# Linear-attention block, top-two mixture of eight experts and gated MLP

A Trainium2 kernel in raw Bass, and a series of changes to it. Each change is traced through the code, then its result is given.

The kernel handles 4,096 tokens of 128 channels as eight chunks of 512 (`NC`, `CH`), and the expert work as 36 pairs of 128-slot tiles (`PAIRS`). Each engine has its own instruction queue inside `nc.Block()`; the compute queues walk one common list, `STEPS`, and SyncE issues most of the bulk loads and stores. SBUF buffers such as `work` and `moe` are carved into small rings indexed by `c % 2`, `r % 2`, `r % WB` or `r % XB`, and the eight PSUM banks are shared between phases under several names. Order between engines comes from named semaphores: a producer raises a count with `then_inc`, and a consumer waits for the count that stands for its chunk or pair. The final stage multiplies the MLP result by the SiLU of the expert mixture, adds `x`, and stores each chunk from one of two `o_rows` slots.

## The inputs

The reference program's inputs, by name, type and shape:

~~~text
L0_attn_x: float32 [2, 2048, 128]
L0_attn_cpe1_w: float32 [128, 1, 3]
L0_attn_cpe1_b: float32 [128]
L0_attn_norm1_g: float32 [128]
L0_attn_norm1_b: float32 [128]
L0_attn_in_w: float32 [128, 128]
L0_attn_in_b: float32 [128]
L0_attn_actp_w: float32 [128, 128]
L0_attn_actp_b: float32 [128]
L0_attn_dwc_w: float32 [128, 1, 3]
L0_attn_dwc_b: float32 [128]
L0_attn_qk_w: float32 [128, 256]
L0_attn_qk_b: float32 [256]
L0_attn_lepe_w: float32 [128, 1, 3]
L0_attn_lepe_b: float32 [128]
L0_attn_out_w: float32 [128, 128]
L0_attn_out_b: float32 [128]
L0_attn_cpe2_w: float32 [128, 1, 3]
L0_attn_cpe2_b: float32 [128]
L0_attn_norm2_g: float32 [128]
L0_attn_norm2_b: float32 [128]
L0_attn_fc1_w: float32 [128, 512]
L0_attn_fc1_b: float32 [512]
L0_attn_fc2_w: float32 [512, 128]
L0_attn_fc2_b: float32 [128]
L0_ffn_Wg: float32 [8, 128]
L0_ffn_W1: float32 [8, 256, 128]
L0_ffn_W2: float32 [8, 256, 128]
L0_ffn_W3: float32 [8, 128, 256]
~~~

## The kernel

This version passes the check below. Parts that the changes do not touch are left out, as marked.

~~~python
from contextlib import ExitStack
import numpy as np
import concourse.bass as bass
from concourse import mybir
F32 = mybir.dt.float32
BF16 = mybir.dt.bfloat16
I32 = mybir.dt.int32
ALU = mybir.AluOpType
ACT = mybir.ActivationFunctionType
AX = mybir.AxisListType
P = 128
BATCH, SEQ, C = 2, 2048, 128
HEADS = 16
HD = C // HEADS
HID = 4 * C
E = 8
EH = 2 * C
N = BATCH * SEQ
NT = N // P
CH = 512
TPC = CH // P
PADDED = SEQ + 2
EPS = 1e-5
Z_EPS = 1e-6
SLOT_TILES = 2 * NT + E
SLOTS = SLOT_TILES * P
ZT = 9
ROW = C + 2
NOWHERE = 1 << 20
NC = N // CH
PER = SEQ // CH
NG = NC // 2
PAIRS = SLOT_TILES // 2
XB, WB = 5, 3
A_ORDER = ("aS.0 aS.1 aN.0 aN.1 aT.0 aT.1 aS.2 aN.2 aN.3 aT.2 aT.3 aL.0 aL.1 aS.3 aN.4 aN.5 aT.4 aT.5 aL.2 aL.3 aG.0 "
           "bA.0 bA.1 aN.6 aN.7 aT.6 aT.7 aL.4 aL.5 aL.6 aL.7 aG.1 bA.2 bA.3 R").split()
B_ORDER = ("bV.0 bT.0 bT.1 bV.1 bS.0 bT.2 bT.3 K3 bN.0 bK.0 bS.1 bK.1 R2 bN.1 bP.0 bA.4 bA.5 bP.1 bK.2 bV.2 bK.3 "
# ... lines 38 to 40 left out
C_ORDER = ("cA.4 cA.5 cV.2 cA.6 cA.7 cV.3 dA.0 dA.1 cS.4 cS.5 cS.6 cS.7 dG.0 dG.1 dG.2 dG.3 dV.0 dN.0 cQ.4 cK.4 dT.0 "
           "cQ.5 cK.5 dO.0 dN.1 cT.4 cKV.4 dT.1 cQ.6 cK.6 dO.1 dA.2 dA.3 cT.5 cKV.5 dV.1 dN.2 cQ.7 cK.7 dT.2 cT.6 "
           "cKV.6 dO.2 dN.3 cT.7 cKV.7 dT.3 cE.1 dO.3").split()
D_ORDER = ("dA.4 dA.5 dG.4 dG.5 dV.2 dN.4 eA.0 eA.1 dT.4 eV.0 dO.4 dN.5 eT.0 eT.1 dT.5 eS.0 dO.5 dG.6 dG.7 eN.0 dA.6 dA.7 "
# ... lines 45 to 66 left out
def spread(some, among):
    order, at = [], 0
    for i, step in enumerate(among):
        order.append(step)
        upto = (i + 1) * len(some) // len(among)
        order += some[at:upto]
        at = upto
    return order
ORDER = [step.split(".") for step in A_ORDER + B_ORDER + C_ORDER + spread(D_ORDER, moe_order()) + mlp_order()]
STEPS = [(step[0], *map(int, step[1:])) for step in ORDER]
VEC = {}
# ... lines 78 to 83 left out
NVEC = _c
WCOL = {}
# ... lines 86 to 90 left out
NWCOL = _c
KCOL = {}
_c = 0
for _name, _w in (("ident", P), ("headblock", P), ("rope", P), ("rope_t", P), ("headmask", HEADS),
                  ("before", P), ("tile_before", 2 * NT * E), ("same_expert", 2 * E), ("prefer", E),
                  ("expert_before", E * E), ("slot_tile", SLOT_TILES)):
    if _name == "before":
        NSTAY = _c
    KCOL[_name] = (_c, _w)
    _c += _w
NKCOL = _c
def shape_constants():
    k = np.zeros((P, NKCOL), np.float32)
    def put(name, a):
        at, w = KCOL[name]
        k[:, at:at + w] = a
# ... lines 107 to 130 left out
def build(nc, x, vecs, row_biases, weights, w12, w3, consts, result_rows, out):
    with ExitStack() as ctx:
        def sb(name, shape, dt=F32):
            return ctx.enter_context(nc.sbuf_tensor(name, shape, dt))
        slot_x = nc.dram_tensor("slot_x", [SLOTS, ROW], F32).ap()
        y_tok = nc.dram_tensor("y_tok", [2 * N, C], F32).ap()
# ... lines 137 to 154 left out
        row_b = sb("row_b", [P, 2 * C])
        kb1, fc2_b = row_b[:, 0:C], row_b[:, C:2 * C]
        qb1 = sb("qb1", [P, 1])
        kb_hi, kb_mid = (sb(n, [3, C], BF16) for n in ("kb_hi", "kb_mid"))
        kb3 = sb("kb3", [3, C], BF16)
        minus_one = sb("minus_one", [P, 1])
        neg_half = sb("neg_half", [P, 2 * TPC])
        mark = sb("mark", [P, 1])
        def carve(name, *sizes):
            whole, at = sb(name, [P, sum(sizes)]), 0
            for size in sizes:
                yield whole[:, at:at + size]
                at += size
        def twice(a):
            return [a[:, i * CH:(i + 1) * CH] for i in range(2)]
        norm_b, aff_b, e_q, e_k, k_tok, lepe, v_tok = carve("work", *[2 * CH] * 6, 2 * TPC * (C + 1))
        norm_b, aff_b, e_q, e_k, k_tok, lepe = map(twice, (norm_b, aff_b, e_q, e_k, k_tok, lepe))
        v_tok = v_tok.rearrange("p (s k n) -> p s k n", s=2, k=TPC)
        att, prod, norm_e = norm_b, aff_b, e_k
        kb_rest, kb_rest2, kb_sel, kb_sel2 = (lepe[1][0:3, i * C:(i + 1) * C] for i in range(4))
        moe = sb("moe", [P, XB * 2 * ROW + WB * 4 * EH + 2 * 2 * P + 2 * CH + 2 * CH + XB * 2 * C])
        at = 0
        xs = moe[:, at:at + XB * 2 * ROW].rearrange("p (r u c) -> p r u c", r=XB, u=2)
        at += XB * 2 * ROW
        w12b = moe[:, at:at + WB * 4 * EH].rearrange("p (r u n) -> p r u n", r=WB, u=2)
        at += WB * 4 * EH
        xs_t = moe[:, at:at + 2 * 2 * P].rearrange("p (r n) -> p r n", r=2)
        at += 2 * 2 * P
        s1 = moe[:, at:at + 2 * CH].rearrange("p (r n) -> p r n", r=2)
        at += 2 * CH
        gg_t = moe[:, at:at + 2 * CH].rearrange("p (r n) -> p r n", r=2)
        at += 2 * CH
        ys = moe[:, at:at + XB * 2 * C].rearrange("p (r u c) -> p r u c", r=XB, u=2)
        te = NT * E
# ... lines 189 to 191 left out
        kon_r = moe[:, 8 * te:8 * te + NKCOL - NSTAY]
        stats = sb("stats", [P, 2, 2 * TPC, 6])
        msum, mdif, vsum, mean, mdif2, vsum2, var_e, rstd, dev = (
            sb(n, [P, 2, 2 * TPC]) for n in ("msum", "mdif", "vsum", "mean", "mdif2", "vsum2", "var_e", "rstd", "dev"))
# ... lines 196 to 222 left out
        bank = [ctx.enter_context(nc.psum_tensor(f"bank{i}", [P, 512], F32)) for i in range(8)]
        T_B = [bank[0], bank[1], bank[5], bank[6]]
        K_B, IN_B, GATE_B = bank[2], bank[3], bank[4]
        Q_C, K_C, KV_C = bank[5], bank[6], bank[7]
        NUM_D, OUT_D = bank[0], bank[1]
        H1_M, H2_M, XY_M = bank[3], bank[4], bank[2]
        T_E, K_E = bank[5:7], bank[7]
        F_E, S_E = bank[0:4], bank[5:7]
        def v(name, i=0):
            at, w = VEC[name]
            return vec[:, at + i:at + i + 1]
        def w(name, a=0, b=None):
            at, n = WCOL[name]
            return wts[:, at + a:at + (n if b is None else b)]
        def k(name, parts=P):
            at, n = KCOL[name]
            if at >= NSTAY:
                return kon_r[0:parts, at - NSTAY:at - NSTAY + n]
            return kon[0:parts, at:at + n]
        def quarters(a):
            return [a[:, P * i:P * (i + 1)] for i in range(TPC)]
        def padded(buf, c, shift=0):
            at = c // PER * PADDED + 1 + c % PER * CH + shift
            return buf[:, at:at + CH]
        def flat(buf, c):
            return buf[:, c * CH:(c + 1) * CH]
        def row(rows, c):
            return rows[:, c * TPC * ROW:(c + 1) * TPC * ROW].rearrange("p (t r) -> p t r", r=ROW)
        def halo(c):
            return min(c + 2, (c // PER + 1) * PER)
        WD = C + HEADS
        def prior(kind, i):
            return sum(step[0] == kind for step in STEPS[:i])
        names = """ld_vec ld_w ld_wg ld_w3 ld_k ld_kr ld_rows ld_kb set_zero set_pads set_const set_cw set_kb3 set_b set_v1 zero_x
          st mv rs dv a_n a_row1 a_tr a_xnt a_lg a_l r_step r_exp r_mask r_totc r_totb r_rank r_done s_meta s_scat0 s_scat1
          b_ctr b_left b_x1 b_tr b_nm b_back b_aff b_in b_gate b_xi b_act c_ctr c_left c_cv c_v c_q c_rq c_eq c_qt c_k c_ek c_kt
          c_vt c_vtok c_kv c_acc f_kvs f_kvr1 f_kvr f_m f_mk d_gate d_ctr d_left d_lp d_nd d_de d_rd d_at d_atT d_sum d_ac
          d_out d_x2 e_ctr e_left e_x3 e_tr e_nm e_back e_aff e_f1 e_h e_s e_so m_xt m_xtc m_h1 m_s1 m_h2 m_g m_y m_ys
          f_z f_t f_w f_m2 f_o f_st0 f_st1 ld_xr""".split()
        names += [f"ld_x{c}" for c in range(NC)] + [f"m_ld{r}" for r in range(XB)] + [f"m_st{r}" for r in range(XB)]
        names += [f"m_w{r}" for r in range(WB)] + ["ld_y0", "ld_y1"]
        S = {n: ctx.enter_context(nc.semaphore(n)) for n in names}
        USES = [len(range(r, PAIRS, XB)) for r in range(XB)]
        def experts(engine, r):
            return nc.values_load_multi_w_load_instructions(
                texp_i[0:1, 2 * r:2 * r + 8], engines=(engine,), min_val=0, max_val=E - 1,
                skip_runtime_bounds_check_because="texp_i is a count clamped to E - 1")[1]
        block = ctx.enter_context(nc.Block())
        @block.sync
        def _(sp):
            for c in range(NC):
                sp.dma_start(flat(x_tok, c).rearrange("p (t c) -> p t c", c=C),
                             x[c * CH:(c + 1) * CH, :].rearrange("(t p) c -> p t c", p=P)).then_inc(S[f"ld_x{c}"], 16)
            for c in range(NC):
                sp.wait_ge(S["a_n"], c + 1)
                sp.dma_start(row(rows1, c)[:, :, 0:C], row(rows0, c)[:, :, 0:C]).then_inc(S["a_row1"], 16)
            sp.wait_ge(S["r_done"], 2)
            sp.wait_ge(S["s_scat1"], 16 * NT)
            sp.wait_ge(S["s_scat0"], 16 * NT)
            for r in range(PAIRS):
                if r % 4 == 0:
                    expert = experts(mybir.EngineType.SP, r)
                if r >= XB:
                    sp.wait_ge(S[f"m_st{r % XB}"], 32 * (r // XB))
                sp.dma_start(xs[:, r % XB, :, :], slot_x[r * 2 * P:(r + 1) * 2 * P, :].rearrange("(u p) c -> p u c", p=P))\
                    .then_inc(S[f"m_ld{r % XB}"], 16)
                if r >= WB:
                    sp.wait_ge(S["m_h2"], r - WB + 1)
                for u in range(2):
                    sp.dma_start(w12b[:, r % WB, u, :], w12[:, bass.ds(expert[2 * (r % 4) + u] * (2 * EH), 2 * EH)])\
                        .then_inc(S[f"m_w{r % WB}"], 16)
            sp.wait_ge(S["d_lp"], NC)
            sp.wait_ge(S["c_kv"], NC)
            sp.wait_ge(S["d_ctr"], NC)
            sp.dma_start(x_again.rearrange("p (t c) -> p t c", c=C), x.rearrange("(t p) c -> p t c", p=P))\
                .then_inc(S["ld_xr"], 16)
            def load_y(c):
                sp.dma_start(y_rows[c % 2].rearrange("p (t s c) -> p t (s c)", s=2, c=C),
                             y_tok[c * 2 * CH:(c + 1) * 2 * CH, :].rearrange("(t p s) c -> p t (s c)", p=P, s=2))\
                    .then_inc(S[f"ld_y{c % 2}"], 16)
            for r in range(XB):
                sp.wait_ge(S[f"m_st{r}"], 32 * USES[r])
            load_y(0)
            load_y(1)
            for c in range(NC):
                if c + 2 < NC:
                    sp.wait_ge(S["f_z"], c + 1)
                    load_y(c + 2)
                sp.wait_ge(S["f_o"], c + 1)
                sp.dma_start(out[c * CH:(c + 1) * CH, :].rearrange("(t p) c -> p t c", p=P),
                             o_rows[c % 2].rearrange("p (t c) -> p t c", c=C)).then_inc(S[f"f_st{c % 2}"], 16)
            sp.wait_ge(S["f_st0"], 16 * NC // 2)
            sp.wait_ge(S["f_st1"], 16 * NC // 2)
        @block.gpsimd
        def _(pool):
            pool.memset(neg_half[:, :], -0.5).then_inc(S["set_const"], 1)
            pool.memset(fill, 0.0).then_inc(S["set_zero"], 1)
            pool.wait_ge(S["set_zero"], 1)
            pool.memset(fill.bitcast(I32)[:, C:ZT * ROW:ROW], NOWHERE).then_inc(S["set_zero"], 1)
            def zero_pads(buf):
                edges = buf[:, :].rearrange("p (b n) -> p b n", b=BATCH)
                pool.memset(edges[:, :, 0:PADDED:PADDED - 1], 0.0).then_inc(S["set_pads"], 1)
            for buf in (padA, padB, padC):
                zero_pads(buf)
            pool.wait_ge(S["set_const"], 1)
            def root(group):
                pool.wait_ge(S["mv"], 3 * group + 3)
                pool.tensor_tensor(rstd[:, group % 2, :], var_e[:, group % 2, :], neg_half[:, :], ALU.pow).then_inc(S["rs"], 1)
            def route():
                pool.wait_ge(S["ld_kr"], 16)
                for dst, name in ((before_b, "before"), (tile_b, "tile_before"), (same_b, "same_expert")):
                    pool.tensor_copy(dst[:, :], k(name)).then_inc(S["set_b"], 1)
                pool.wait_ge(S["ld_rows"], 16)
                pool.wait_ge(S["r_done"], 1)
                pool.wait_ge(S["a_row1"], 16 * NC)
                pool.wait_ge(S["zero_x"], 16 * (SLOT_TILES // ZT))
                for s, rows in ((1, rows1), (0, rows0)):
                    meta = rows[:, :].rearrange("p (t r) -> p t r", r=ROW)
                    pool.tensor_copy(meta[:, :, C].bitcast(I32), res_rows[:, :, s]).then_inc(S["s_meta"], 1)
                    pool.tensor_copy(meta[:, :, C + 1], prob[:, :, s]).then_inc(S["s_meta"], 1)
                pool.wait_ge(S["s_meta"], 4)
                for s, rows in ((1, rows1), (0, rows0)):
                    for t in range(NT):
                        pool.indirect_dma_start(out=slot_x[:, :],
                                                out_offset=bass.IndirectOffsetOnAxis(slot_i[:, s, t:t + 1], 0),
                                                in_=rows[:, t * ROW:(t + 1) * ROW], in_offset=None).then_inc(S[f"s_scat{s}"], 16)
            def store_pair(r):
                pool.wait_ge(S["m_ys"], r + 1)
                for u in range(2):
                    pool.indirect_dma_start(out=y_tok[:, :],
                                            out_offset=bass.IndirectOffsetOnAxis(xs[:, r % XB, u, C:C + 1].bitcast(I32), 0),
                                            in_=ys[:, r % XB, u, :], in_offset=None, bounds_check=2 * N - 1,
                                            oob_is_err=False).then_inc(S[f"m_st{r % XB}"], 16)
            for step in STEPS:
                if step[0] == "aS":
                    root(step[1])
                elif step[0] == "R":
                    route()
                elif step[0] == "eS":
                    root(2 * NG + step[1])
                elif step[0] == "Y":
                    store_pair(step[1])
        def settle(act, func):
            nc.scalar.activation(mark[:, 0:1], ones_b[:, 0:1], func)
        @block.scalar
        def _(act):
# ... lines 369 to 375 left out
            def fill_slots(some):
                for i in some:
                    act.dma_start(zero_v[:, i * ZT * ROW:(i + 1) * ZT * ROW], fill).then_inc(S["zero_x"], 16)
# ... lines 379 to 381 left out
            def a_copy(c):
                act.wait_ge(S["a_tr"], c + 1)
                nc.scalar.activation(padded(padA, c), bank[c % 4][:, :], ACT.Copy).then_inc(S["a_xnt"], 1)
                fill_slots([c])
                if c == NC - 1:
                    act.dma_start(wts[:, 0:WCOL["wg"][0]], weights[:, 0:WCOL["wg"][0]]).then_inc(S["ld_w"], 16)
                    act.dma_start(w3s[:, :], w3).then_inc(S["ld_w3"], 16)
            def a_logits(b):
                act.wait_ge(S["a_lg"], b + 1)
                nc.scalar.activation(lg[:, b * NT // 2:(b + 1) * NT // 2, :],
                                     bank[4 + b][:, 0:te // 2].rearrange("p (t e) -> p t e", e=E), ACT.Copy).then_inc(S["a_l"], 1)
            def r_exp():
                act.wait_ge(S["r_exp"], 1)
                nc.scalar.activation(pt_e[:, 1, :], pt_e[:, 0, :], ACT.Exp).then_inc(S["r_exp"], 1)
            def b_center(c):
                if c == 0:
                    act.wait_ge(S["ld_vec"], 16)
                    act.wait_ge(S["set_cw"], 1)
                act.wait_ge(S["a_xnt"], c + 1)
                nc.scalar.activation(flat(x1_all, c), padded(padA, c), ACT.Identity, bias=v("cpe1_b"),
                                     scale=cw1[:, 0:1]).then_inc(S["b_ctr"], 1)
            def b_deviation(h):
                act.wait_ge(S["mv"], 3 * (NG + h) + 3)
                nc.scalar.activation(dev[:, h % 2, :], var_e[:, h % 2, :], ACT.Sqrt).then_inc(S["dv"], 1)
            def b_affine(c):
                act.wait_ge(S["b_back"], c + 1)
                if c >= 2:
                    act.wait_ge(S["b_gate"], c - 1)
                nc.scalar.activation(aff_b[c % 2], K_B[:, :], ACT.Identity, bias=v("norm1_b"),
                                     scale=v("norm1_g")).then_inc(S["b_aff"], 1)
            def b_evict(c):
                if c == 0:
                    act.wait_ge(S["set_pads"], 3)
                act.wait_ge(S["b_in"], c + 1)
                nc.scalar.activation(padded(padB, c), IN_B[:, :], ACT.Identity, bias=v("in_b")).then_inc(S["b_xi"], 1)
                act.wait_ge(S["b_gate"], c + 1)
                nc.scalar.activation(flat(act_all, c), GATE_B[:, :], ACT.Identity, bias=v("actp_b")).then_inc(S["b_act"], 1)
            def c_center(c):
                if c == 0:
                    act.wait_ge(S["zero_x"], 16 * (SLOT_TILES // ZT))
                act.wait_ge(S["b_xi"], c + 1)
                nc.scalar.activation(padded(padC, c), padded(padB, c), ACT.Identity, bias=v("dwc_b"),
                                     scale=v("dwc_w", 1)).then_inc(S["c_ctr"], 1)
            def c_silu(c):
                act.wait_ge(S["c_cv"], c + 1)
                nc.scalar.activation(padded(padC, c), padded(padC, c), ACT.Silu).then_inc(S["c_v"], 1)
            def c_exp_q(c):
                act.wait_ge(S["c_q"], c + 1)
                if c >= 2:
                    act.wait_ge(S["c_qt"], c - 1)
                nc.scalar.activation(e_q[c % 2], Q_C[:, :], ACT.Exp, bias=v("q_b")).then_inc(S["c_rq"], 1)
            def c_exp_k(c):
                act.wait_ge(S["c_k"], c + 1)
                if c >= 2:
                    act.wait_ge(S["c_kt"], c - 1)
                nc.scalar.activation(e_k[c % 2], K_C[:, :], ACT.Exp, bias=minus_one[:, 0:1]).then_inc(S["c_ek"], 1)
            def c_values(c):
                act.wait_ge(S["c_vt"], c + 1)
                if c >= 2:
                    act.wait_ge(S["c_kv"], c - 1)
                nc.scalar.activation(v_tok[:, c % 2, :, 0:C], Q_C[:, :].rearrange("p (k n) -> p k n", k=TPC), ACT.Copy)\
                    .then_inc(S["c_vtok"], 1)
            def d_gate(c):
                act.wait_ge(S["b_act"], c + 1)
                nc.scalar.activation(flat(act_all, c), flat(act_all, c), ACT.Silu).then_inc(S["d_gate"], 1)
            def d_center(c):
                act.wait_ge(S["c_v"], c + 1)
                if c >= 2:
                    act.wait_ge(S["d_ac"], c - 1)
                nc.scalar.activation(lepe[c % 2], padded(padC, c), ACT.Identity, bias=v("lepe_b"),
                                     scale=v("lepe_w", 1)).then_inc(S["d_ctr"], 1)
            def e_center(c):
                act.wait_ge(S["d_x2"], c + 1)
                nc.scalar.activation(flat(x1_all, c), padded(padA, c), ACT.Identity, bias=v("cpe2_b"),
                                     scale=cw1[:, 1:2]).then_inc(S["e_ctr"], 1)
            def e_affine(c):
                act.wait_ge(S["e_back"], c + 1)
                act.wait_ge(S["d_ac"], c + 1)
                nc.scalar.activation(flat(aff_e, c), K_E[:, :], ACT.Identity, bias=v("norm2_b"),
                                     scale=v("norm2_g")).then_inc(S["e_aff"], 1)
            def e_gelu(c, i):
                if c == i == 0:
                    act.wait_ge(S["s_scat0"], 16 * NT)
                if c >= 2:
                    act.wait_ge(S["e_s"], c - 1)
                act.wait_ge(S["e_f1"], 4 * c + i + 1)
                nc.scalar.activation(hid[:, c % 2, i, :], F_E[i][:, :], ACT.Gelu, bias=v("fc1_b", i)).then_inc(S["e_h"], 1)
            def m_turned(r):
                act.wait_ge(S["m_xt"], r + 1)
                if r >= 2:
                    act.wait_ge(S["m_h2"], r - 1)
                nc.scalar.activation(xs_t[:, r % 2, :], XY_M[:, 0:2 * P], ACT.Copy).then_inc(S["m_xtc"], 1)
            def m_silu(r):
                act.wait_ge(S["m_h1"], r + 1)
                if r >= 2:
                    act.wait_ge(S["m_g"], r - 1)
                nc.scalar.activation(s1[:, r % 2, :], H1_M[:, :], ACT.Silu).then_inc(S["m_s1"], 1)
            def f_tanh(c):
                act.wait_ge(S["f_z"], c + 1)
                if c >= 2:
                    act.wait_ge(S["f_w"], c - 1)
                nc.scalar.activation(gate[c % 2], mix[c % 2], ACT.Tanh, scale=0.5).then_inc(S["f_t"], 1)
            for step in STEPS:
                kind, n = step[0], step[1] if len(step) > 1 else 0
# ... lines 486 to 527 left out
        def _(dve):
            dve.memset(ones_b[:, :], 1.0).then_inc(S["set_v1"], 1)
            dve.memset(minus_one[:, :], -1.0).then_inc(S["set_v1"], 1)
            for i in range(2):
                dve.memset(v_tok[:, i, :, C:C + 1], 1.0).then_inc(S["set_v1"], 1)
            def moments(group):
                at = group % 2
# ... lines 535 to 546 left out
            def normalize(dst, src, group, j):
                return dve.tensor_scalar(dst, src, mean[:, group % 2, j:j + 1], rstd[:, group % 2, j:j + 1],
                                         ALU.subtract, ALU.mult)
            def a_stats(group):
                for c in (2 * group, 2 * group + 1):
                    dve.wait_ge(S[f"ld_x{c}"], 16)
                    for i, t in enumerate(quarters(flat(x_tok, c))):
                        ins = dve.bn_stats(stats[:, group % 2, c % 2 * TPC + i, :], t)
                ins.then_inc(S["st"], 1)
                moments(group)
            def a_normalize(c):
                dve.wait_ge(S["rs"], c // 2 + 1)
                for i, t in enumerate(quarters(flat(x_tok, c))):
                    ins = normalize(row(rows0, c)[:, i, 0:C], t, c // 2, c % 2 * TPC + i)
                ins.then_inc(S["a_n"], 1)
            def small_biases():
                dve.wait_ge(S["ld_vec"], 16)
                dve.wait_ge(S["ld_kb"], 16)
                dve.tensor_scalar(cw1[:, 0:1], v("cpe1_w", 1), 1.0, None, ALU.add)
                dve.tensor_scalar(cw1[:, 1:2], v("cpe2_w", 1), 1.0, None, ALU.add)
                dve.tensor_scalar(qb1[:, :], v("q_b"), 1.0, None, ALU.add)
                dve.tensor_scalar(kb1, kb1, 1.0, None, ALU.add).then_inc(S["set_cw"], 1)
# ... lines 569 to 585 left out
            def step_(ins):
                steps[0] += 1
                ins.then_inc(S["r_step"], 1)
            def settled():
                dve.wait_ge(S["r_step"], steps[0])
            def over_e(a):
                return a.unsqueeze(2).broadcast_to([P, NT, E])
# ... lines 593 to 648 left out
            def slot_experts():
                step_(dve.tensor_tensor(texp[:, :, :], k("slot_tile", 1).unsqueeze(2).broadcast_to([1, SLOT_TILES, E]),
                                        cnt[0:1, 2, :].unsqueeze(1).broadcast_to([1, SLOT_TILES, E]), ALU.is_ge))
                settled()
                step_(dve.tensor_reduce(texp_f[:, :], texp[:, :, :], AX.X, ALU.add))
                settled()
                dve.tensor_scalar(texp_i[:, :], texp_f[:, :], float(E - 1), None, ALU.min).then_inc(S["r_done"], 1)
            def tap(dst, src, weight, c, side, after, done):
                dve.wait_ge(S[after], c + 1)
                dve.scalar_tensor_tensor(dst, padded(src, c, side), v(weight, 1 + side), dst, ALU.mult, ALU.add)\
                    .then_inc(S[done], 1)
            def taps(ph, dst, src, weight, h, done):
                two = (2 * h, 2 * h + 1)
                for c in two:
                    tap(dst(c), src, weight, c, -1, ph + "_ctr", ph + "_left")
                for c in two:
                    tap(dst(c), src, weight, c, 1, ph + "_left", done)
            def b_taps(h):
                if h == 0:
                    dve.wait_ge(S["set_pads"], 3)
                dve.wait_ge(S["a_xnt"], NC)
                taps("b", lambda c: flat(x1_all, c), padA, "cpe1_w", h, "b_x1")
            def psum_stats(ph, banks, group, h):
                for c in (2 * h, 2 * h + 1):
                    dve.wait_ge(S[ph + "_tr"], c + 1)
                    for i, t in enumerate(quarters(banks(c))):
                        ins = dve.bn_stats(stats[:, group % 2, c % 2 * TPC + i, :], t)
                ins.then_inc(S["st"], 1)
                moments(group)
            def psum_normalize(ph, banks, dst, group, c):
                dve.wait_ge(S["rs"], group + 1)
                if c >= 2:
                    dve.wait_ge(S[ph + "_back"], c - 1)
                for i, t in enumerate(quarters(banks(c))):
                    ins = normalize(dst[c % 2][:, P * i:P * (i + 1)], t, group, c % 2 * TPC + i)
                ins.then_inc(S[ph + "_nm"], 1)
            def b_bank(c):
                return T_B[c % 2 + 2 * (c // 2 == 1)]
            def b_normalize(h):
                dve.wait_ge(S["dv"], h + 1)
                dve.reciprocal(rstd[:, h % 2, :], dev[:, h % 2, :]).then_inc(S["rs"], 1)
                for c in (2 * h, 2 * h + 1):
                    psum_normalize("b", b_bank, norm_b, NG + h, c)
            def c_taps(h):
                dve.wait_ge(S["b_xi"], halo(2 * h + 1))
                taps("c", lambda c: padded(padC, c), padB, "dwc_w", h, "c_cv")
            def c_query(c):
                dve.wait_ge(S["c_rq"], c + 1)
                dve.tensor_scalar(e_q[c % 2], e_q[c % 2], 1.0, None, ALU.min).then_inc(S["c_eq"], 1)
                dve.wait_ge(S["c_eq"], c + 1)
                dve.scalar_tensor_tensor(padded(padA, c), Q_C[:, :], qb1[:, 0:1], e_q[c % 2], ALU.add, ALU.max)\
                    .then_inc(S["c_qt"], 1)
            def c_key(c):
                dve.wait_ge(S["c_ek"], c + 1)
                if c >= 2:
                    dve.wait_ge(S["c_kv"], c - 1)
                dve.scalar_tensor_tensor(k_tok[c % 2], e_k[c % 2], 1.0, K_C[:, :], ALU.min, ALU.max).then_inc(S["c_kt"], 1)
            def c_mixer(b):
                dve.wait_ge(S["c_kv"], PER * (b + 1))
                dve.tensor_copy(kv_sum[:, b, :], KV_C[:, 0:C + 1]).then_inc(S["c_acc"], 1)
                dve.wait_ge(S["c_acc"], b + 1)
# ... lines 710 to 716 left out
            def d_taps(h):
                dve.wait_ge(S["c_v"], halo(2 * h + 1))
                taps("d", lambda c: lepe[c % 2], padC, "lepe_w", h, "d_lp")
            def d_attend(c):
# ... lines 721 to 728 left out
                if c == 0:
                    dve.wait_ge(S["b_back"], NC)
                if c >= 2:
                    dve.wait_ge(S["d_atT"], c - 1)
# ... lines 733 to 738 left out
            def d_gated(c):
                dve.wait_ge(S["d_atT"], c + 1)
                dve.wait_ge(S["d_lp"], c + 1)
                dve.tensor_tensor(lepe[c % 2], lepe[c % 2], NUM_D[:, :], ALU.add).then_inc(S["d_sum"], 1)
                dve.wait_ge(S["d_sum"], c + 1)
                dve.wait_ge(S["d_gate"], c + 1)
                if c == 0:
                    dve.wait_ge(S["b_gate"], NC)
                if c >= 2:
                    dve.wait_ge(S["d_out"], c - 1)
                dve.tensor_tensor(prod[c % 2], lepe[c % 2], flat(act_all, c), ALU.mult).then_inc(S["d_ac"], 1)
            def d_residual(c):
                dve.wait_ge(S["d_out"], c + 1)
                dve.scalar_tensor_tensor(padded(padA, c), OUT_D[:, :], v("out_b"), flat(x1_all, c), ALU.add, ALU.add)\
                    .then_inc(S["d_x2"], 1)
            def e_taps(h):
                dve.wait_ge(S["d_x2"], halo(2 * h + 1))
                taps("e", lambda c: flat(x1_all, c), padA, "cpe2_w", h, "e_x3")
            def e_bank(c):
                return T_E[c % 2]
            def e_normalize(h):
                if h == 0:
                    dve.wait_ge(S["c_kt"], NC)
                for c in (2 * h, 2 * h + 1):
                    psum_normalize("e", e_bank, norm_e, 2 * NG + h, c)
            def m_gated(r):
                dve.wait_ge(S["m_h2"], r + 1)
                dve.wait_ge(S["m_s1"], r + 1)
                if r >= 2:
                    dve.wait_ge(S["m_y"], r - 1)
                dve.tensor_tensor(gg_t[:, r % 2, :], s1[:, r % 2, :], H2_M[:, :], ALU.mult).then_inc(S["m_g"], 1)
            def m_result(r):
                dve.wait_ge(S["m_y"], r + 1)
                if r >= XB:
                    dve.wait_ge(S[f"m_st{r % XB}"], 32 * (r // XB))
                dve.tensor_tensor(ys[:, r % XB, :, :], XY_M[:, 2 * P:4 * P].rearrange("p (u c) -> p u c", u=2),
                                  xs[:, r % XB, :, C + 1:C + 2].broadcast_to([P, 2, C]), ALU.mult).then_inc(S["m_ys"], 1)
            def f_mixture(c):
                y2 = y_rows[c % 2].rearrange("p (k s n) -> p k s n", s=2, n=C)
                dve.wait_ge(S[f"ld_y{c % 2}"], 16 * (c // 2 + 1))
                dve.tensor_tensor(mix[c % 2].rearrange("p (k n) -> p k n", k=TPC), y2[:, :, 0, :], y2[:, :, 1, :], ALU.add)\
                    .then_inc(S["f_z"], 1)
                dve.wait_ge(S["f_t"], c + 1)
                dve.scalar_tensor_tensor(gate[c % 2], gate[c % 2], 1.0, mix[c % 2], ALU.add, ALU.mult).then_inc(S["f_w"], 1)
            def f_output(c):
                dve.wait_ge(S["e_s"], c + 1)
                dve.tensor_tensor(s_out[c % 2].rearrange("p (t n) -> p t n", n=C),
                                  S_E[c % 2][:, :].rearrange("p (t n) -> p t n", n=C),
                                  fc2_b.unsqueeze(1).broadcast_to([P, TPC, C]), ALU.add).then_inc(S["e_so"], 1)
                dve.wait_ge(S["e_so"], c + 1)
                dve.wait_ge(S["f_w"], c + 1)
                dve.scalar_tensor_tensor(s_out[c % 2], s_out[c % 2], 0.5, gate[c % 2], ALU.mult, ALU.mult)\
                    .then_inc(S["f_m2"], 1)
                dve.wait_ge(S["f_m2"], c + 1)
                dve.wait_ge(S["ld_xr"], 16)
                if c >= 2:
                    dve.wait_ge(S[f"f_st{c % 2}"], 16 * (c // 2))
                dve.tensor_tensor(o_rows[c % 2], s_out[c % 2], flat(x_again, c), ALU.add).then_inc(S["f_o"], 1)
            for step in STEPS:
                kind, n = step[0], step[1] if len(step) > 1 else 0
                if kind == "aS":
                    a_stats(n)
                    if n == NG - 1:
                        small_biases()
                elif kind == "aN":
                    a_normalize(n)
                elif kind == "R":
                    route()
                elif kind == "R2":
                    slot_experts()
                elif kind == "K3":
                    split_bias()
# ... lines 811 to 847 left out
        def _(pe):
            ident = k("ident")
            pe.wait_ge(S["ld_k"], 16)
            def turn(dst, src, done):
                for i, t in enumerate(src):
                    mm = nc.tensor.transpose(dst[:, P * i:P * (i + 1)], t, ident)
                mm.then_inc(S[done], 1)
            def a_turn(c):
                pe.wait_ge(S["a_n"], c + 1)
                if c >= 4:
                    pe.wait_ge(S["a_xnt"], c - 3)
                turn(bank[c % 4], [row(rows0, c)[:, i, 0:C] for i in range(TPC)], "a_tr")
            def a_logits(c):
                if c == 0:
                    pe.wait_ge(S["ld_wg"], 16)
                pe.wait_ge(S["a_xnt"], c + 1)
                for i, t in enumerate(quarters(padded(padA, c))):
                    at = (c % PER * TPC + i) * E
                    mm = nc.tensor.matmul(bank[4 + c // PER][:, at:at + E], t, w("wg"), start=True, stop=True)
                if c % PER == PER - 1:
                    mm.then_inc(S["a_lg"], 1)
# ... lines 869 to 884 left out
            def b_turn(c):
                pe.wait_ge(S["b_x1"], c + 1)
                if c < 2:
                    pe.wait_ge(S["a_xnt"], NC)
                elif c < 4:
                    pe.wait_ge(S["r_done"], 1)
                else:
                    pe.wait_ge(S["b_nm"], c - 3 if c < 6 else c - 1)
                turn(T_B[c % 2 + 2 * (c // 2 == 1)], quarters(flat(x1_all, c)), "b_tr")
            def b_back(c):
                pe.wait_ge(S["b_nm"], c + 1)
                if c:
                    pe.wait_ge(S["b_aff"], c)
                turn(K_B, quarters(norm_b[c % 2]), "b_back")
            def b_project(c):
# ... lines 900 to 903 left out
                if c:
                    pe.wait_ge(S["b_xi"], c)
                nc.tensor.matmul(IN_B[:, :], w("in_w"), aff_b[c % 2], start=True, stop=True).then_inc(S["b_in"], 1)
                if c:
                    pe.wait_ge(S["b_act"], c)
                nc.tensor.matmul(GATE_B[:, :], w("actp_w"), aff_b[c % 2], start=True, stop=True).then_inc(S["b_gate"], 1)
            def c_query(c):
                base = c // PER * PER
                if c == 0:
                    pe.wait_ge(S["b_nm"], PER)
                pe.wait_ge(S["c_v"], c + 1)
                if c:
                    pe.wait_ge(S["c_qt"], c)
                if base + max(c % PER - 1, 0):
                    pe.wait_ge(S["c_vtok"], base + max(c % PER - 1, 0))
                nc.tensor.matmul(Q_C[:, :], w("q_w"), padded(padC, c), start=True, stop=True).then_inc(S["c_q"], 1)
            def c_key(c):
                if c == 0:
                    pe.wait_ge(S["set_kb3"], 5)
                else:
                    pe.wait_ge(S["c_kt"], c)
                for i, t in enumerate(quarters(padded(padC, c))):
                    nc.tensor.matmul(K_C[:, P * i:P * (i + 1)], t, w("k_w"), start=True, stop=False)
                    mm = nc.tensor.matmul(K_C[:, P * i:P * (i + 1)], ones_b[0:3, :], kb3[:, :], start=False, stop=True)
                mm.then_inc(S["c_k"], 1)
            def c_values(c):
                base = c // PER * PER
                pe.wait_ge(S["c_qt"], base + min(c % PER + 2, PER))
                if c:
                    pe.wait_ge(S["c_vtok"], c)
                turn(Q_C, quarters(padded(padC, c)), "c_vt")
            def c_outer(c):
                pe.wait_ge(S["c_kt"], c + 1)
                pe.wait_ge(S["c_vtok"], c + 1)
                if c == PER:
# ... lines 939 to 943 left out
            def c_mixer(b):
                pe.wait_ge(S["f_kvs"], b + 1)
                nc.tensor.matmul(KV_C[:, 0:C], k("rope"), kv_s[:, b, :], start=True, stop=True).then_inc(S["f_kvr1"], 1)
                pe.wait_ge(S["f_kvr"], b + 1)
                nc.tensor.matmul(KV_C[:, 2 * P:2 * P + C], k("rope_t"), kv_r[:, b, :], start=True, stop=True).then_inc(S["f_m"], 1)
            def d_attend(c):
                if c == 0:
                    pe.wait_ge(S["b_nm"], NC)
                pe.wait_ge(S["f_mk"], 2 * (c // PER) + 2)
                pe.wait_ge(S["c_qt"], c + 1)
# ... lines 954 to 960 left out
            def d_turn(c):
                pe.wait_ge(S["d_at"], c + 1)
                turn(NUM_D, quarters(att[c % 2]), "d_atT")
            def d_project(c):
                pe.wait_ge(S["d_ac"], c + 1)
                nc.tensor.matmul(OUT_D[:, :], w("out_w"), prod[c % 2], start=True, stop=True).then_inc(S["d_out"], 1)
            def e_turn(c):
                pe.wait_ge(S["e_x3"], c + 1)
                if c < 2:
                    pe.wait_ge(S["c_kt"], NC)
                    pe.wait_ge(S["c_vtok"], NC)
                else:
                    pe.wait_ge(S["e_nm"], c - 1)
                turn(T_E[c % 2], quarters(flat(x1_all, c)), "e_tr")
            def e_back(c):
                pe.wait_ge(S["e_nm"], c + 1)
                if c:
                    pe.wait_ge(S["e_aff"], c)
                else:
                    pe.wait_ge(S["f_mk"], 2 * BATCH)
                turn(K_E, quarters(norm_e[c % 2]), "e_back")
            def e_hidden(c, i):
                if c == 0:
                    pe.wait_ge(S["d_x2"], NC)
                    pe.wait_ge(S["m_s1"], PAIRS)
                    pe.wait_ge(S["m_ys"], PAIRS)
                else:
                    pe.wait_ge(S["e_h"], 4 * c + i - 3)
# ... lines 989 to 991 left out
            def e_result(c):
                pe.wait_ge(S["e_h"], 4 * c + 4)
                pe.wait_ge(S["e_x3"], c + 1)
                if c < 2:
                    pe.wait_ge(S["e_nm"], NC)
                else:
                    pe.wait_ge(S["e_so"], c - 1)
# ... lines 999 to 1006 left out
            def m_turn(r, i):
                pe.wait_ge(S[f"m_ld{r % XB}"], 16 * (r // XB + 1))
                if r == 0:
                    pe.wait_ge(S["b_aff"], NC)
                if prior("Y", i):
                    pe.wait_ge(S["m_ys"], prior("Y", i))
                for u in range(2):
                    mm = nc.tensor.transpose(XY_M[:, u * P:(u + 1) * P], xs[:, r % XB, u, 0:C], ident)
                mm.then_inc(S["m_xt"], 1)
            def m_hidden(r, half):
                if half == 0:
# ... lines 1018 to 1024 left out
                    else:
                        pe.wait_ge(S["b_xi"], NC)
                        pe.wait_ge(S["b_act"], NC)
                elif r:
                    pe.wait_ge(S["m_g"], r)
                into = (H1_M, H2_M)[half]
                for a in range(2):
                    for u in range(2):
                        at = half * EH + a * P
                        mm = nc.tensor.matmul(into[:, (2 * a + u) * P:(2 * a + u + 1) * P], w12b[:, r % WB, u, at:at + P],
                                              xs_t[:, r % 2, u * P:(u + 1) * P], start=True, stop=True)
                mm.then_inc(S[("m_h1", "m_h2")[half]], 1)
            def m_result(r, i):
                if r == 0:
                    pe.wait_ge(S["ld_w3"], 16)
                pe.wait_ge(S["m_g"], r + 1)
                pe.wait_ge(S["m_xtc"], prior("X", i))
                if r:
                    pe.wait_ge(S["m_ys"], r)
                for u in range(2):
                    for a in range(2):
                        mm = nc.tensor.matmul(XY_M[:, (2 + u) * P:(3 + u) * P], gg_t[:, r % 2, (2 * a + u) * P:(2 * a + u + 1) * P],
                                              w3s[:, bass.ds(expert[2 * r + u] * (2 * C) + a * C, C)],
                                              start=(a == 0), stop=(a == 1))
                mm.then_inc(S["m_y"], 1)
            for i, step in enumerate(STEPS):
                kind, n = step[0], step[1] if len(step) > 1 else 0
                if kind == "aT":
                    a_turn(n)
                elif kind == "aL":
                    a_logits(n)
                elif kind == "R":
                    route()
                elif kind == "R2":
# ... lines 1059 to 1097 left out
def kernel(**inputs):
# ... lines 1099 to 1101 left out
    A = {n[len("L0_attn_"):]: a for n, a in f.items() if n.startswith("L0_attn_")}
# ... lines 1103 to 1116 left out
    args = [nc.dram_tensor(n, a.shape, mybir.dt.from_np(a.dtype), kind="ExternalInput").ap() for n, a in arrays.items()]
    out = nc.dram_tensor("out", (N, C), F32, kind="ExternalOutput").ap()
# ... lines 1119 to 1122 left out
~~~

## The check

Each version is built for the chip and then run in the instruction-level simulator with its race detector on. The run must end, and the outputs must be finite and agree with the reference within bounds. A version can fail by a data race (a PSUM bank conflict among them), a semaphore race, a deadlock, NaN or inf, wrong values, a read of memory that it has not written, or a refusal by the build. The simulator fills memory that was never written with NaN and refuses most reads of bytes that still belong to an earlier tile.

## Change 1, to the kernel above

~~~diff
--- before.py
+++ after.py
@@ -167,10 +167,10 @@
                 at += size
         def twice(a):
             return [a[:, i * CH:(i + 1) * CH] for i in range(2)]
-        norm_b, aff_b, e_q, e_k, k_tok, lepe, v_tok = carve("work", *[2 * CH] * 6, 2 * TPC * (C + 1))
-        norm_b, aff_b, e_q, e_k, k_tok, lepe = map(twice, (norm_b, aff_b, e_q, e_k, k_tok, lepe))
+        norm_b, aff_b, conv_c, e_q, e_k, k_tok, lepe, v_tok = carve("work", *[2 * CH] * 7, 2 * TPC * (C + 1))
+        norm_b, aff_b, conv_c, e_q, e_k, k_tok, lepe = map(twice, (norm_b, aff_b, conv_c, e_q, e_k, k_tok, lepe))
         v_tok = v_tok.rearrange("p (s k n) -> p s k n", s=2, k=TPC)
-        att, prod, norm_e = norm_b, aff_b, e_k
+        att, prod, norm_e = norm_b, aff_b, conv_c
         kb_rest, kb_rest2, kb_sel, kb_sel2 = (lepe[1][0:3, i * C:(i + 1) * C] for i in range(4))
         moe = sb("moe", [P, XB * 2 * ROW + WB * 4 * EH + 2 * 2 * P + 2 * CH + 2 * CH + XB * 2 * C])
         at = 0
@@ -258,7 +258,7 @@
           b_ctr b_left b_x1 b_tr b_nm b_back b_aff b_in b_gate b_xi b_act c_ctr c_left c_cv c_v c_q c_rq c_eq c_qt c_k c_ek c_kt
           c_vt c_vtok c_kv c_acc f_kvs f_kvr1 f_kvr f_m f_mk d_gate d_ctr d_left d_lp d_nd d_de d_rd d_at d_atT d_sum d_ac
           d_out d_x2 e_ctr e_left e_x3 e_tr e_nm e_back e_aff e_f1 e_h e_s e_so m_xt m_xtc m_h1 m_s1 m_h2 m_g m_y m_ys
-          f_z f_t f_w f_m2 f_o f_st0 f_st1 ld_xr""".split()
+          f_z f_t f_w f_m2 f_o f_st ld_xr""".split()
         names += [f"ld_x{c}" for c in range(NC)] + [f"m_ld{r}" for r in range(XB)] + [f"m_st{r}" for r in range(XB)]
         names += [f"m_w{r}" for r in range(WB)] + ["ld_y0", "ld_y1"]
         S = {n: ctx.enter_context(nc.semaphore(n)) for n in names}
@@ -310,9 +310,8 @@
                     load_y(c + 2)
                 sp.wait_ge(S["f_o"], c + 1)
                 sp.dma_start(out[c * CH:(c + 1) * CH, :].rearrange("(t p) c -> p t c", p=P),
-                             o_rows[c % 2].rearrange("p (t c) -> p t c", c=C)).then_inc(S[f"f_st{c % 2}"], 16)
-            sp.wait_ge(S["f_st0"], 16 * NC // 2)
-            sp.wait_ge(S["f_st1"], 16 * NC // 2)
+                             o_rows[c % 2].rearrange("p (t c) -> p t c", c=C)).then_inc(S["f_st"], 16)
+            sp.wait_ge(S["f_st"], 16 * NC)
         @block.gpsimd
         def _(pool):
             pool.memset(neg_half[:, :], -0.5).then_inc(S["set_const"], 1)
@@ -417,14 +416,14 @@
                 act.wait_ge(S["b_gate"], c + 1)
                 nc.scalar.activation(flat(act_all, c), GATE_B[:, :], ACT.Identity, bias=v("actp_b")).then_inc(S["b_act"], 1)
             def c_center(c):
+                act.wait_ge(S["b_xi"], c + 1)
+                nc.scalar.activation(conv_c[c % 2], padded(padB, c), ACT.Identity, bias=v("dwc_b"),
+                                     scale=v("dwc_w", 1)).then_inc(S["c_ctr"], 1)
+            def c_silu(c):
                 if c == 0:
                     act.wait_ge(S["zero_x"], 16 * (SLOT_TILES // ZT))
-                act.wait_ge(S["b_xi"], c + 1)
-                nc.scalar.activation(padded(padC, c), padded(padB, c), ACT.Identity, bias=v("dwc_b"),
-                                     scale=v("dwc_w", 1)).then_inc(S["c_ctr"], 1)
-            def c_silu(c):
                 act.wait_ge(S["c_cv"], c + 1)
-                nc.scalar.activation(padded(padC, c), padded(padC, c), ACT.Silu).then_inc(S["c_v"], 1)
+                nc.scalar.activation(padded(padC, c), conv_c[c % 2], ACT.Silu).then_inc(S["c_v"], 1)
             def c_exp_q(c):
                 act.wait_ge(S["c_q"], c + 1)
                 if c >= 2:
@@ -691,7 +690,7 @@
                     psum_normalize("b", b_bank, norm_b, NG + h, c)
             def c_taps(h):
                 dve.wait_ge(S["b_xi"], halo(2 * h + 1))
-                taps("c", lambda c: padded(padC, c), padB, "dwc_w", h, "c_cv")
+                taps("c", lambda c: conv_c[c % 2], padB, "dwc_w", h, "c_cv")
             def c_query(c):
                 dve.wait_ge(S["c_rq"], c + 1)
                 dve.tensor_scalar(e_q[c % 2], e_q[c % 2], 1.0, None, ALU.min).then_inc(S["c_eq"], 1)
@@ -758,7 +757,7 @@
                 return T_E[c % 2]
             def e_normalize(h):
                 if h == 0:
-                    dve.wait_ge(S["c_kt"], NC)
+                    dve.wait_ge(S["c_v"], NC)
                 for c in (2 * h, 2 * h + 1):
                     psum_normalize("e", e_bank, norm_e, 2 * NG + h, c)
             def m_gated(r):
@@ -792,7 +791,7 @@
                 dve.wait_ge(S["f_m2"], c + 1)
                 dve.wait_ge(S["ld_xr"], 16)
                 if c >= 2:
-                    dve.wait_ge(S[f"f_st{c % 2}"], 16 * (c // 2))
+                    dve.wait_ge(S["f_st"], 16 * (c - 1))
                 dve.tensor_tensor(o_rows[c % 2], s_out[c % 2], flat(x_again, c), ALU.add).then_inc(S["f_o"], 1)
             for step in STEPS:
                 kind, n = step[0], step[1] if len(step) > 1 else 0
@@ -1039,8 +1038,6 @@
                     pe.wait_ge(S["ld_w3"], 16)
                 pe.wait_ge(S["m_g"], r + 1)
                 pe.wait_ge(S["m_xtc"], prior("X", i))
-                if r:
-                    pe.wait_ge(S["m_ys"], r)
                 for u in range(2):
                     for a in range(2):
                         mm = nc.tensor.matmul(XY_M[:, (2 + u) * P:(3 + u) * P], gg_t[:, r % 2, (2 * a + u) * P:(2 * a + u + 1) * P],
~~~

The change moves the c convolution and `norm_e` into a new two-slot `conv_c`, merges `f_st0` and `f_st1` into `f_st`, and drops the PE's `m_ys` wait in `m_result`. Two things are to be checked: whether `f_st` at `16 * (c - 1)` proves that store c-2 has finished, and whether `c_silu(c)` reads `conv_c[c % 2]` before `c_center(c + 2)` overwrites it.

SyncE issues store c once `f_o` reaches c + 1 and waits for no earlier store in between. `f_output(2)` waits for `f_st` at 16, and `f_output(0)` and `f_output(1)` have no such wait, so stores 0 and 1 can both be in flight there. The Trainium skill, in "DMA: Bandwidth & Descriptors", says that early increments of a second DMA can fill the count of the first. So 16 does not prove store 0. This fault is met late: SyncE loads no `y_rows` before `d_ctr` is 8, and `d_center(7)` waits for `c_v` at 8.

Chunks 4 and 6 share `conv_c[0]`. `c_taps` waits for `c_ctr` and `c_silu` for `c_cv`, so in `cA.4 cA.5 cV.2 cA.6 cA.7 cV.3` the `cA` steps are `c_center`, and `cS.4` comes later. `c_center(6)` waits only for `b_xi` at 7. `b_evict(6)` raises that, and `C_ORDER` holds no b step, so it was issued before `c_center(4)`. No semaphore orders the write of `c_center(6)` behind that of `c_center(4)` or its taps, and `c_silu(4)` is issued after both. The two writes race.

Verdict: it fails with a data race.

Result: the version failed with a data race.

~~~text
RaceCondition: Single-core race (core 0)
WRITE(work) without proper synchronization with prior op WRITE(work) which is Activation instruction #86, but this WRITE is only synchronized with Activation instructions through #84.
Prior Instruction I-1388 : ACT Activation wait:S[b_xi]>=5 out=[dt.float32@work_set+2048:[[8200, 128], [1, 512]]] in=[dt.float32@late_set+6211:[[8260, 128], [1, 512]], dt.float32@vec_set+11:[[28, 128], [1, 1]], dt.float32@vec_set+9:[[28, 128], [1, 1]], 0] func=ActivationFunctionType.Identity  update:S[c_ctr]++1
Current Instruction I-1392 : ACT Activation wait:S[b_xi]>=7 out=[dt.float32@work_set+2048:[[8200, 128], [1, 512]]] in=[dt.float32@late_set+7235:[[8260, 128], [1, 512]], dt.float32@vec_set+11:[[28, 128], [1, 1]], dt.float32@vec_set+9:[[28, 128], [1, 1]], 0] func=ActivationFunctionType.Identity  update:S[c_ctr]++1
~~~

## Change 2, to the kernel above

This one passes the check and is taken as given; a later change starts from it.

~~~diff
--- before.py
+++ after.py
@@ -167,10 +167,10 @@
                 at += size
         def twice(a):
             return [a[:, i * CH:(i + 1) * CH] for i in range(2)]
-        norm_b, aff_b, e_q, e_k, k_tok, lepe, v_tok = carve("work", *[2 * CH] * 6, 2 * TPC * (C + 1))
-        norm_b, aff_b, e_q, e_k, k_tok, lepe = map(twice, (norm_b, aff_b, e_q, e_k, k_tok, lepe))
+        norm_b, aff_b, conv_c, e_q, e_k, k_tok, lepe, v_tok = carve("work", *[2 * CH] * 7, 2 * TPC * (C + 1))
+        norm_b, aff_b, conv_c, e_q, e_k, k_tok, lepe = map(twice, (norm_b, aff_b, conv_c, e_q, e_k, k_tok, lepe))
         v_tok = v_tok.rearrange("p (s k n) -> p s k n", s=2, k=TPC)
-        att, prod, norm_e = norm_b, aff_b, e_k
+        att, prod, norm_e = norm_b, aff_b, conv_c
         kb_rest, kb_rest2, kb_sel, kb_sel2 = (lepe[1][0:3, i * C:(i + 1) * C] for i in range(4))
         moe = sb("moe", [P, XB * 2 * ROW + WB * 4 * EH + 2 * 2 * P + 2 * CH + 2 * CH + XB * 2 * C])
         at = 0
~~~

## Change 3, to the kernel above

~~~diff
--- before.py
+++ after.py
@@ -258,7 +258,7 @@
           b_ctr b_left b_x1 b_tr b_nm b_back b_aff b_in b_gate b_xi b_act c_ctr c_left c_cv c_v c_q c_rq c_eq c_qt c_k c_ek c_kt
           c_vt c_vtok c_kv c_acc f_kvs f_kvr1 f_kvr f_m f_mk d_gate d_ctr d_left d_lp d_nd d_de d_rd d_at d_atT d_sum d_ac
           d_out d_x2 e_ctr e_left e_x3 e_tr e_nm e_back e_aff e_f1 e_h e_s e_so m_xt m_xtc m_h1 m_s1 m_h2 m_g m_y m_ys
-          f_z f_t f_w f_m2 f_o f_st0 f_st1 ld_xr""".split()
+          f_z f_t f_w f_m2 f_o f_st ld_xr""".split()
         names += [f"ld_x{c}" for c in range(NC)] + [f"m_ld{r}" for r in range(XB)] + [f"m_st{r}" for r in range(XB)]
         names += [f"m_w{r}" for r in range(WB)] + ["ld_y0", "ld_y1"]
         S = {n: ctx.enter_context(nc.semaphore(n)) for n in names}
@@ -310,9 +310,8 @@
                     load_y(c + 2)
                 sp.wait_ge(S["f_o"], c + 1)
                 sp.dma_start(out[c * CH:(c + 1) * CH, :].rearrange("(t p) c -> p t c", p=P),
-                             o_rows[c % 2].rearrange("p (t c) -> p t c", c=C)).then_inc(S[f"f_st{c % 2}"], 16)
-            sp.wait_ge(S["f_st0"], 16 * NC // 2)
-            sp.wait_ge(S["f_st1"], 16 * NC // 2)
+                             o_rows[c % 2].rearrange("p (t c) -> p t c", c=C)).then_inc(S["f_st"], 16)
+            sp.wait_ge(S["f_st"], 16 * NC)
         @block.gpsimd
         def _(pool):
             pool.memset(neg_half[:, :], -0.5).then_inc(S["set_const"], 1)
@@ -792,7 +791,7 @@
                 dve.wait_ge(S["f_m2"], c + 1)
                 dve.wait_ge(S["ld_xr"], 16)
                 if c >= 2:
-                    dve.wait_ge(S[f"f_st{c % 2}"], 16 * (c // 2))
+                    dve.wait_ge(S["f_st"], 16 * (c - 1))
                 dve.tensor_tensor(o_rows[c % 2], s_out[c % 2], flat(x_again, c), ALU.add).then_inc(S["f_o"], 1)
             for step in STEPS:
                 kind, n = step[0], step[1] if len(step) > 1 else 0
~~~

The change replaces the output-store semaphores `f_st0` and `f_st1` by one semaphore, `f_st`, and restates the waits on it. Two things are to be checked: whether `f_st` at `16 * (c - 1)` in `f_output(c)` proves that the store reading `o_rows[c % 2]` has finished, and whether the sync engine's last wait, `16 * NC`, covers every store.

`f_output(2)` writes `o_rows[0]`, which store 0 reads, and its wait is now `f_st` at 16 * (2 - 1) = 16. SyncE waits for `f_o` at 1 before store 0 and at 2 before store 1; between the two it waits for `f_z`, never for `f_st`. Under `if c >= 2`, `f_output(0)` and `f_output(1)` raise `f_o` without any `f_st` wait. Stores 0 and 1 can therefore both be in flight while VectorE stands at 16.

Each store has 128 partitions outermost, so it adds its 16 as sixteen increments of 1 from sixteen DMA engines. The Trainium skill, in "DMA: Bandwidth & Descriptors", states that two DMAs in flight on one semaphore can satisfy a wait with a mixture. Eight increments from each store make 16 while half of store 0 is still outstanding. VectorE may then overwrite rows of `o_rows[0]` that have not been copied out.

SyncE's last wait is 16 * 8 = 128, and eight stores add exactly 128, so that count needs every increment. The last wait holds; the wait in `f_output` is a race on `f_st`.

Verdict: it fails with a semaphore race.

Result: the version failed with a semaphore race.

~~~text
SemaphoreRace: DVE (I-2951) waits for semaphore $204 f_st >= 16, which can be met by SP (I-706) (incremented it to 16) and also by SP (I-710) (incremented it to 32): on hardware the wait may pass after either.
~~~

## Change 4, on top of change 2

~~~diff
--- before.py
+++ after.py
@@ -417,14 +417,14 @@
                 act.wait_ge(S["b_gate"], c + 1)
                 nc.scalar.activation(flat(act_all, c), GATE_B[:, :], ACT.Identity, bias=v("actp_b")).then_inc(S["b_act"], 1)
             def c_center(c):
+                act.wait_ge(S["b_xi"], c + 1)
+                nc.scalar.activation(conv_c[c % 2], padded(padB, c), ACT.Identity, bias=v("dwc_b"),
+                                     scale=v("dwc_w", 1)).then_inc(S["c_ctr"], 1)
+            def c_silu(c):
                 if c == 0:
                     act.wait_ge(S["zero_x"], 16 * (SLOT_TILES // ZT))
-                act.wait_ge(S["b_xi"], c + 1)
-                nc.scalar.activation(padded(padC, c), padded(padB, c), ACT.Identity, bias=v("dwc_b"),
-                                     scale=v("dwc_w", 1)).then_inc(S["c_ctr"], 1)
-            def c_silu(c):
                 act.wait_ge(S["c_cv"], c + 1)
-                nc.scalar.activation(padded(padC, c), padded(padC, c), ACT.Silu).then_inc(S["c_v"], 1)
+                nc.scalar.activation(padded(padC, c), conv_c[c % 2], ACT.Silu).then_inc(S["c_v"], 1)
             def c_exp_q(c):
                 act.wait_ge(S["c_q"], c + 1)
                 if c >= 2:
@@ -691,7 +691,7 @@
                     psum_normalize("b", b_bank, norm_b, NG + h, c)
             def c_taps(h):
                 dve.wait_ge(S["b_xi"], halo(2 * h + 1))
-                taps("c", lambda c: padded(padC, c), padB, "dwc_w", h, "c_cv")
+                taps("c", lambda c: conv_c[c % 2], padB, "dwc_w", h, "c_cv")
             def c_query(c):
                 dve.wait_ge(S["c_rq"], c + 1)
                 dve.tensor_scalar(e_q[c % 2], e_q[c % 2], 1.0, None, ALU.min).then_inc(S["c_eq"], 1)
@@ -1039,8 +1039,6 @@
                     pe.wait_ge(S["ld_w3"], 16)
                 pe.wait_ge(S["m_g"], r + 1)
                 pe.wait_ge(S["m_xtc"], prior("X", i))
-                if r:
-                    pe.wait_ge(S["m_ys"], r)
                 for u in range(2):
                     for a in range(2):
                         mm = nc.tensor.matmul(XY_M[:, (2 + u) * P:(3 + u) * P], gg_t[:, r % 2, (2 * a + u) * P:(2 * a + u + 1) * P],
~~~

The change runs the c convolution in `conv_c`, has only `c_silu` write its chunks of `padC`, and drops the PE's `m_ys` wait in `m_result`. Two things are to be checked: whether `XY_M[:, 2 * P:4 * P]` is read for pair r-1 before `m_result(r)` rewrites it, and whether each `conv_c` slot is read by `c_silu(c)` before `c_center(c + 2)` writes it.

VectorE's `m_result(r-1)` reads `XY_M[:, 2 * P:4 * P]` and raises `m_ys`. The PE's `m_result(r)` now waits for `m_g` at r + 1 and for `m_xtc`. `m_gated(r)` waits on `m_h2`, `m_s1` and `m_y`, none of which counts that read, so this place is left to the order of the expert steps, which is not printed, and to the `m_ys` wait in the PE's `m_turn`. It is not reached first: expert steps follow `C_ORDER`, and there the PE's `c_query(7)` waits for `c_v` at 8.

`conv_c` has two slots, so chunks 4 and 6 share slot 0. `c_taps` waits for `c_ctr` and `c_silu` for `c_cv`, which makes `cA` the `c_center` steps. `C_ORDER` begins `cA.4 cA.5 cV.2 cA.6 cA.7`, with `cS.4` further on. `c_center(6)` waits only for `b_xi` at 7, raised by `b_evict(6)`, which was issued before `C_ORDER` began. That count covers neither the write of `c_center(4)` nor the taps on it.

The Trainium skill, in "PSUM — Partial Sum Buffer", calls ScalarE's queue strict FIFO, so `c_center(6)` goes ahead of `c_silu(4)`. Slot 0 is overwritten with no semaphore ordering the two writes, and chunk 4 is lost.

Verdict: it fails with a data race.

Result: the version failed with a data race.

~~~text
RaceCondition: Single-core race (core 0)
WRITE(work) without proper synchronization with prior op WRITE(work) which is Activation instruction #86, but this WRITE is only synchronized with Activation instructions through #84.
Prior Instruction I-1389 : ACT Activation wait:S[b_xi]>=5 out=[dt.float32@work_set+2048:[[8200, 128], [1, 512]]] in=[dt.float32@late_set+6211:[[8260, 128], [1, 512]], dt.float32@vec_set+11:[[28, 128], [1, 1]], dt.float32@vec_set+9:[[28, 128], [1, 1]], 0] func=ActivationFunctionType.Identity  update:S[c_ctr]++1
Current Instruction I-1393 : ACT Activation wait:S[b_xi]>=7 out=[dt.float32@work_set+2048:[[8200, 128], [1, 512]]] in=[dt.float32@late_set+7235:[[8260, 128], [1, 512]], dt.float32@vec_set+11:[[28, 128], [1, 1]], dt.float32@vec_set+9:[[28, 128], [1, 1]], 0] func=ActivationFunctionType.Identity  update:S[c_ctr]++1
~~~
